# A change to a kernel

A Trainium2 kernel in Tile. Each change is traced through the code before it is run; then its result is given, and at the end why.

## The inputs

From the reference program:

~~~python
kernel_name = 'mk_conv_attn_hybrid_d2_conv_nchw256_9d83c4'
~~~

The reference program's inputs, by name, type and shape:

~~~text
x: float32 [4, 256, 32, 32]
L0_conv_norm_w: float32 [256]
L0_conv_norm_b: float32 [256]
L0_conv_skip_scale: float32 [1]
L0_conv_m_inw: float32 [4, 256, 64]
L0_conv_m_convw: float32 [4, 128, 4]
L0_conv_m_convb: float32 [4, 128]
L0_conv_m_xpw: float32 [4, 36, 128]
L0_conv_m_dtw: float32 [4, 128, 4]
L0_conv_m_dtb: float32 [4, 128]
L0_conv_m_alog: float32 [4, 128, 16]
L0_conv_m_d: float32 [4, 128]
L0_conv_m_outw: float32 [4, 64, 128]
L0_conv_qdw_w: float32 [4, 64, 3]
L0_conv_qdw_b: float32 [4]
L0_conv_qpw_w: float32 [4, 4, 1]
L0_conv_qpw_b: float32 [4]
L0_conv_rdw_w: float32 [256, 1, 3]
L0_conv_rdw_b: float32 [256]
L0_conv_rpw_w: float32 [256, 256, 1]
L0_conv_rpw_b: float32 [256]
L0_conv_fdw_w: float32 [512, 1, 3]
L0_conv_fdw_b: float32 [512]
L0_conv_fpw_w: float32 [256, 512, 1]
L0_conv_fpw_b: float32 [256]
L0_conv_lc_w: float32 [256, 1, 3]
L0_conv_lc_b: float32 [256]
L0_conv_attn_inw: float32 [768, 256]
L0_conv_attn_inb: float32 [768]
L0_conv_attn_outw: float32 [256, 256]
L0_conv_attn_outb: float32 [256]
L0_conv_lgn_w: float32 [256]
L0_conv_lgn_b: float32 [256]
L0_conv_fc_w: float32 [256, 512]
L0_conv_fc_b: float32 [256]
L0_conv_dwc_w: float32 [256, 1, 3, 3]
L0_conv_dwc_b: float32 [256]
L0_conv_proj_w: float32 [256, 256]
L0_conv_proj_b: float32 [256]
L1_attn_Wq: float32 [256, 256]
L1_attn_bq: float32 [256]
L1_attn_Wk: float32 [256, 256]
L1_attn_bk: float32 [256]
L1_attn_Wv: float32 [256, 256]
L1_attn_bv: float32 [256]
L1_ffn_gate_w: float32 [256, 16]
L1_ffn_gate_b: float32 [16]
L1_ffn_w1: float32 [16, 256, 512]
L1_ffn_w2: float32 [16, 256, 512]
L1_ffn_w3: float32 [16, 512, 256]
~~~

## The kernel

This version passes the check below. Parts that the changes do not touch are left out, as marked.

~~~python
import contextlib
import numpy as np
import concourse.bacc as bacc
import concourse.bass as bass
import concourse.tile as tile
from concourse import mybir
from concourse.bass_utils import run_bass_kernel_spmd
F32 = mybir.dt.float32
BF16 = mybir.dt.bfloat16
AF = mybir.ActivationFunctionType
ALU = mybir.AluOpType
AX = mybir.AxisListType
PSUM = bass.MemoryType.PSUM
B, C, HH, WW = 4, 256, 32, 32
N = HH * WW
NP = N + 2
P = 128
CT = C // P
NT = N // P
NB, DM, DIN, DS, DTR, K = 4, 64, 128, 16, 4, 4
NH, HD = 8, 32
NE, HID = 16, 512
DB, XL = P // DS, K - 1
# ... lines 24 to 30 left out
EPS = 1e-5
QSCALE = 1.0 / HD**0.5
# ... lines 33 to 43 left out
def _pack(i):
# ... lines 45 to 49 left out
    def cols(a):
# ... lines 51 to 99 left out
    pick = np.zeros((3, 32 // DB, DB, 32 // DB, DS, DB), np.float32)
# ... lines 101 to 103 left out
    grp = np.kron(np.eye(16, dtype=np.float32), np.full((8, 8), 1.0 / (8 * N), np.float32))
# ... lines 105 to 120 left out
        self.keys = [("bank", id(self))]
        self.ops = []
class Plan:
    LATENCY = {"PE": 250, "DVE": 130, "ACT": 150, "POOL": 150, "SP": 100}
    def __init__(self):
        self.main, self.fill, self.low = {}, {}, {}
        self.writer, self.readers = {}, {}
        self.banks, self.position, self.count = [], -1, 0
        self.group, self.side = None, None
    def bank(self):
        bank = Bank()
        self.alive = getattr(self, "alive", [])
        self.alive.append(bank)
        return bank
    @contextlib.contextmanager
    def beside(self, first, last, low=False):
        self.group, self.side = [], self.low if low else self.fill
        yield
        for i, op in enumerate(self.group):
            op["at"] = first + (last - first) * i / len(self.group)
        self.group = None
    def add(self, engine, ns, emit, reads=(), writes=(), bank=None, take=False, give=False, pos=None, lag=0):
        reads, writes = list(reads), list(writes)
        banks = bank if isinstance(bank, list) else [] if bank is None else [bank]
        for bank in banks:
            (reads if give or engine != "PE" else writes).extend(bank.keys)
        deps = []
        for k in reads:
            if k in self.writer:
                deps.append(self.writer[k])
        for k in writes:
            deps.extend(self.readers.get(k, ()))
            if k in self.writer:
                deps.append(self.writer[k])
        op = dict(
            engine=engine, ns=ns, emit=emit, deps=deps, banks=banks, take=take, give=give, pos=pos, lag=lag,
            end=None, at=None, n=self.count,
        )
        self.count += 1
        for bank in banks:
            bank.ops.append(op)
        for k in reads:
            self.readers.setdefault(k, []).append(op)
        for k in writes:
            self.writer[k], self.readers[k] = op, []
        if self.group is None:
            self.main.setdefault(engine, []).append(op)
        else:
            self.group.append(op)
            self.side.setdefault(engine, []).append(op)
        return op
    def run(self):
        time = dict.fromkeys(self.LATENCY, 0.0)
        free = [0.0] * len(self.banks)
        taken = {"main": 0, "fill": 0, "low": 0}
        kinds = {"main": self.main, "fill": self.fill, "low": self.low}
# ... lines 177 to 180 left out
        def start(op, kind):
# ... lines 182 to 186 left out
            if op["take"]:
                n = len(op["banks"])
                open_ = sorted(f for f in free if f is not None)
                most = 3 if kind == "main" else 2 if kind == "fill" or not self.main.get("PE") else 1
# ... lines 191 to 193 left out
                todo, seen = [o for bank in op["banks"] for o in bank.ops], {op["n"]}
# ... lines 195 to 212 left out
        while left:
            choices = []
            for e in time:
                m = best(self.main.get(e, ()), "main", 6, lambda op: True)
                f = best(self.fill.get(e, ()), "fill", 40, lambda op: op["at"] <= self.position)
                low = best(self.low.get(e, ()), "low", 40, lambda op: op["at"] <= self.position)
                if m is None or f is None:
                    pick, kind = (f, "fill") if m is None else (m, "main")
                else:
                    late = self.position - f[1]["at"]
                    if e == "PE":
# ... lines 224 to 226 left out
                    else:
                        is_main = True
                    pick, kind = (m, "main") if is_main else (f, "fill")
                if low is not None and (pick is None or low[0] + (0 if e == "DVE" and kind == "fill" else low[1]["ns"]) <= pick[0] + 100):
                    pick, kind = low, "low"
                if pick is not None:
                    choices.append((pick[0], pick[1]["n"], e, kind, pick[1]))
            if not choices:
                nxt = [op["at"] for k in ("fill", "low") for ops in kinds[k].values() for op in ops if op["at"] > self.position]
                assert nxt, "the plan has a circle"
                self.position = min(nxt)
                continue
            t, _, e, kind, op = min(choices, key=lambda c: c[:2])
            for bank in op["banks"] if op["take"] else ():
                i = min((f, i) for i, f in enumerate(free) if f is not None)[1]
                free[i] = None
                bank.t, bank.i, bank.kind = self.banks[i], i, kind
                taken[kind] += 1
            op["emit"]()
            op["end"] = t + op["ns"] + op["lag"]
            time[e] = t + op["ns"]
            for bank in op["banks"] if op["give"] else ():
                free[bank.i] = op["end"] + self.LATENCY[e]
                taken[bank.kind] -= 1
            if op["pos"] is not None:
                self.position = max(self.position, op["pos"])
            kinds[kind][e].remove(op)
            left -= 1
        self.time = time
def body(tc, g, out):
    nc = tc.nc
    act, mm = nc.scalar.activation, nc.tensor.matmul
    ts, tt, stt = nc.vector.tensor_scalar, nc.vector.tensor_tensor, nc.vector.scalar_tensor_tensor
    HALVES = (slice(0, 512), slice(512, 1024))
    def pool(name, bufs, **kw):
        return tc.tile_pool(name=name, bufs=bufs, **kw)
    with pool("const", 1) as cp, pool("dram", 1, space=bass.MemoryType.DRAM) as drp, contextlib.ExitStack() as late:
        def load(name, shape, src=None, where=None):
            t = (where or cp).tile(shape, F32, tag=name, name=name)
            nc.sync.dma_start(out=t, in_=g[name] if src is None else src)
            return t
        cst = load("const", [P, 7 * P - DB + NE + TT + NTILE + 1])
        ident, grp, avg = cst[:, 0:P], cst[:, P : 2 * P], cst[:, 2 * P : 3 * P]
        c0 = 3 * P
        iota = cst[:, c0 : c0 + NE]
        before, ones = cst[:, c0 + NE : c0 + NE + P], cst[:, c0 + NE + P : c0 + NE + 2 * P]
        c0 += NE + 2 * P
        tok2, itile, ipart = cst[:, c0 : c0 + TT], cst[:, c0 + TT : c0 + TT + NTILE], cst[:, c0 + TT + NTILE : c0 + TT + NTILE + 1]
        strip = cst[:, c0 + TT + NTILE + 1 :]
        vec = load("vec", [P, VCOLS])
        def V(name, j=0, n=1):
            return vec[:, VOFF[name] + j : VOFF[name] + j + n]
        eps = cp.tile([P, 1], F32, tag="eps", name="eps")
# ... lines 280 to 318 stand in the diff
            t = xmp.tile([P, CT, XL + N + 1], F32, tag=f"xm{b}", name=f"xm{b}")
            nc.gpsimd.memset(t[:, :, 0:XL], 0.0)
            nc.gpsimd.memset(t[:, :, XL + N :], 0.0)
            XM.append(t)
        NJ = DIN // DB
        order = [(nb, b) for b in range(B) for nb in range(NB)]
        NBLK = NJ * len(order)
        with pool("mconst", 1) as mc, pool("front", 1) as fp, pool("dts", 2, space=bass.MemoryType.DRAM) as dsp, pool(
            "mps", 1, space=PSUM
        ) as mps:
            m_cu = mc.tile([P, CT, K, DIN], F32, tag="m_cu", name="m_cu")
            m_wdt = mc.tile([P, NB, DIN], F32, tag="m_wdt", name="m_wdt")
            pick = mc.tile([96, 32 // DB, P], BF16, tag="pick", name="pick")
            aneg = mc.tile([P, NB * DS], F32, tag="aneg", name="aneg")
            def block(nb, b):
                q0 = (nb % 2) * DM
                return slice(q0, q0 + DM), XM[b][q0 : q0 + DM, nb // 2]
            def big():
                return mps.tile([P, N], F32, tag="mm", name="mm")
            def front(n):
                nb, b = order[n]
                rows_in, xb = block(nb, b)
                r = state[n] = {}
                def project(part):
                    if part == 0:
                        r["pu"] = big()
                    h = HALVES[part // 2]
                    for k in range(part % 2 * 2, part % 2 * 2 + 2):
                        mm(r["pu"][:, h], m_cu[rows_in, nb // 2, k], xb[:, k + h.start : k + h.stop], start=k == 0, stop=k == K - 1)
                def silu():
                    r["u"] = fp.tile([P, N], F32, tag="u", name="u", bufs=3)
                    act(r["u"], r["pu"], AF.Silu, bias=V("convb", nb), scale=1.0)
                def project_dt():
                    r["pdt"] = big()
                    for h in HALVES:
                        mm(r["pdt"][:, h], m_wdt[:, nb, :], r["u"][:, h], start=True, stop=True)
                def exps():
                    e = r["e"] = fp.tile([P, N], F32, tag="e", name="e")
                    dt = r["dt"] = fp.tile([P, N], F32, tag="dt", name="dt")
                    act(e, r["pdt"], AF.Abs, bias=V("dtb", nb), scale=1.0)
                    act(dt, r["pdt"], AF.Relu, bias=V("dtb", nb), scale=1.0)
                    act(e, e, AF.Exp, scale=-1.0)
                    act(r["pdt"], e, AF.Identity, bias=one, scale=1.0)
                def rest():
                    stt(r["e"], r["pdt"], -1.0, r["e"], ALU.add, ALU.subtract)
                def log():
                    act(r["pdt"], r["pdt"], AF.Ln)
                    nc.gpsimd.tensor_tensor(r["dt"], r["dt"], r["e"], ALU.subtract)
                def dt_out():
                    tt(r["dt"], r["dt"], r["pdt"], ALU.add)
                    r["ds"] = dsp.tile([NJ, DB, N], F32, tag="ds", name="ds")
                    nc.sync.dma_start(out=r["ds"].rearrange("j d n -> (j d) n"), in_=r["dt"])
                def times_u():
                    nc.gpsimd.tensor_tensor(r["e"], r["dt"], r["u"], ALU.mult)
                def part1():
                    p = r["parts"] = fp.tile([P, 3, N], BF16, tag="parts", name="parts")
                    nc.scalar.copy(p[:, 0], r["e"])
                    nc.gpsimd.tensor_tensor(r["e"], r["e"], p[:, 0], ALU.subtract)
                def part2():
                    p = r["parts"]
                    nc.scalar.copy(p[:, 1], r["e"])
                    nc.gpsimd.tensor_tensor(p[:, 2], r["e"], p[:, 1], ALU.subtract)
                def turn():
                    dq = dsp.tile([P, 3, N], BF16, tag="dq", name="dq")
                    nc.sync.dma_start(out=dq, in_=r["parts"])
                    U = r["U"] = fp.tile([96, 4, N], BF16, tag="U", name="U", bufs=2)
                    for q in range(3):
                        nc.sync.dma_start(out=U[32 * q : 32 * q + 32], in_=dq.rearrange("(t c) q n -> q c t n", c=32)[q])
                def spread(c):
                    p = big()
                    for h in HALVES:
                        mm(p[:, h], m_bc[:, nb, c * P : (c + 1) * P], r["u"][:, h], start=True, stop=True)
                    t = r["BC"[c]] = fp.tile([P, N], F32, tag=f"bc{c}", name=f"bc{c}", bufs=2)
                    nc.scalar.copy(t, p)
                return [(i - 5, lambda i=i: project(i)) for i in range(4)] + [
                    (-1, silu), (0, project_dt), (1, exps), (3, rest), (4, log), (5, dt_out), (6, times_u),
                    (8, part1), (8, lambda: spread(0)), (9, lambda: spread(1)), (10, part2), (11, turn),
                ]
            def gate(n):
                nb, b = order[n]
                rows_in, xb = block(nb, b)
                p = big()
                for h in HALVES:
                    mm(p[:, h], m_in[rows_in, nb // 2, DIN:], xb[:, XL + h.start : XL + h.stop], start=True, stop=True)
                state[n]["sz"] = fp.tile([P, N], F32, tag="sz", name="sz")
                act(state[n]["sz"], p, AF.Silu)
            def gated(n):
                nb, b = order[n]
                u = state[n]["u"]
                stt(u, u, V("dd", nb), state[n]["pY"], ALU.mult, ALU.add)
                nc.gpsimd.tensor_tensor(u, u, state[n]["sz"], ALU.mult)
            def project_out(n):
                nb, b = order[n]
                rows_out, xb = block(nb, b)
                po = state[n]["po"] = big()
                for h in HALVES:
                    mm(po[rows_out, h], m_out[:, nb, :], state[n]["u"][:, h], start=True, stop=True)
            def store(n):
                nb, b = order[n]
                rows_out, xb = block(nb, b)
# ... lines 419 to 476 stand in the diff
            fpw = load("fpw", [P, 2 * CT, C])
            inw = load("inw", [P, CT, 3 * C])
            outw = load("outw", [P, CT, C])
            fcw = load("fcw", [P, 2 * CT, C])
            projw = load("projw", [P, CT, C])
            wq, wk, wv = (load(n, [P, CT, C]) for n in ("wq", "wk", "wv"))
            gw = load("gw", [P, CT, NE])
            rows = load("rows", [P, 2 * C + NE], g["rows"].partition_broadcast(P))
            with pool("scan", 4) as sp, pool("yps", 1, space=PSUM) as yps, pool("dps", 2, space=PSUM) as dps:
                dAs, dBus, hss = {}, {}, {}
                def fetch(t):
                    if t < NBLK:
                        dAs[t] = sp.tile([P, N], F32, tag="dA", name="dA", bufs=5)
                        nc.sync.dma_start(out=dAs[t], in_=state[t // NJ]["ds"][t % NJ].unsqueeze(0).to_broadcast([DS, DB, N]))
                def decay(t):
                    if t < NBLK:
                        c = order[t // NJ][0] * NJ + t % NJ
                        act(dAs[t], dAs[t], AF.Exp, scale=aneg[:, c : c + 1])
                def select(t):
                    if t < NBLK:
                        j = t % NJ
                        dBus[t] = dps.tile([P, N], F32, tag="dBu", name="dBu")
                        for h in HALVES:
                            mm(dBus[t][:, h], pick[:, j % 4], state[t // NJ]["U"][:, j // 4, h], start=True, stop=True)
                def add_up(t):
                    if 0 <= t < NBLK:
                        r, j, hs = state[t // NJ], t % NJ, hss.pop(t)
                        if j == 0:
                            r["pY"] = yps.tile([P, N], F32, tag="y", name="pY")
                        for h in HALVES:
                            mm(r["pY"][:, h], strip[:, P - DB - j * DB : 2 * P - DB - j * DB], hs[:, h], start=j == 0, stop=j == NJ - 1)
                with tc.manual_schedule():
                    for t in range(4):
                        fetch(t)
                    for t in range(3):
                        decay(t)
                    for t in range(2):
                        select(t)
                    for t in range(NBLK + 9):
                        n, j = t // NJ, t % NJ
                        if t < NBLK:
                            r = state[n]
                            dBu = dBus.pop(t)
                            tt(dBu, dBu, r["B"], ALU.mult)
                            hs = hss[t] = sp.tile([P, N], F32, tag="hs", name="hs")
                            nc.vector.tensor_tensor_scan(hs, dAs.pop(t), dBu, 0.0, ALU.mult, ALU.add)
                            nc.gpsimd.tensor_tensor(hs, hs, r["C"], ALU.mult)
                        if j == 2 and n > 0:
                            gated(n - 1)
                        select(t + 2)
                        add_up(t - 2)
                        fetch(t + 4)
                        decay(t + 3)
                        for ahead in (1, 2):
                            if n + ahead < len(order):
                                for i, step in fronts[n + ahead]:
                                    if i == j - (ahead - 1) * NJ:
                                        step()
# ... lines 535 to 538 left out
                        if n < len(order) and j == 10:
                            gate(n)
        X = [t[:, :, XL : XL + N] for t in XM]
        plan = Plan()
# ... lines 543 to 547 left out
        with pool("sets", 1) as wp, pool("work", 1) as kp, pool("ps2", 1, space=PSUM) as ps:
            sets, wbufs = [], []
            for s in range(2):
                both = [wp.tile([P, 2 * CT * n], F32, tag=f"b{s}{j}", name=f"b{s}{j}") for j, n in enumerate((N, NP))]
                bufs = [t.rearrange("p (j k n) -> p j k n", j=2, k=CT)[:, j] for t in both for j in range(2)]
# ... lines 553 to 555 left out
                for t in bufs[2:]:
                    nc.gpsimd.memset(t[:, :, 0:1], 0.0)
                    nc.gpsimd.memset(t[:, :, NP - 1 : NP], 0.0)
                sets.append(bufs)
            XI = (HH + 2) * (WW + 2)
            misc = kp.tile([P, N + XI + NP], F32, tag="misc", name="misc")
            rstd, q12 = misc[:, :N], misc[:96, N + XI :]
            xi = misc[:, N : N + XI].rearrange("p (a b) -> p a b", a=HH + 2)
            nc.gpsimd.memset(misc[:, N:], 0.0)
            wbufs.append(misc[:, : 2 * CT * HID + HID // P * C])
# ... lines 566 to 572 left out
            S = [ps.tile([P, N], F32, tag=f"s{i}", name=f"s{i}") for i in range(2)]
            plan.banks = [ps.tile([P, 512], F32, tag=f"k{i}", name=f"k{i}") for i in range(4)]
# ... lines 575 to 577 left out
            def BK(b, j, ks=range(CT), hs=range(2)):
                return [(b % 2, j, k, h) for k in ks for h in hs]
            def keys_of(b, j):
                return lambda ks=range(CT), hs=range(2): BK(b, j, ks, hs)
            def KX(b, ks=range(CT), hs=range(2)):
                return [("x", b, k, h) for k in ks for h in hs]
            add = plan.add
            def taps(b, dst, dkeys, src, skeys, wname, bname, k):
                add("DVE", 810, lambda: ts(dst, src[:, 1 : 1 + N], V(wname, 3 * k + 1), V(bname, k), ALU.mult, ALU.add), skeys, dkeys)
                for o in (0, 2):
                    add(
                        "DVE", 1270, lambda o=o: stt(dst, src[:, o : o + N], V(wname, 3 * k + o), dst, ALU.mult, ALU.add),
                        skeys + dkeys, dkeys,
                    )
            def matmuls(bank, w, m, parts, h, keys):
                for i in range(0, len(parts), 2):
                    def emit(i=i):
                        for k in (i, i + 1):
                            mm(bank.t, w[:, k, m * P : (m + 1) * P], parts[k][:, HALVES[h]], start=k == 0, stop=k == len(parts) - 1)
                    add("PE", 1720, emit, keys[i] + keys[i + 1], (), bank, take=i == 0)
            def prepare():
                bank = plan.bank()
                def bias():
                    for m in range(CT):
                        for k in range(CT):
                            mm(bank.t[:, m : m + 1], fcw[:, CT + k, m * P : (m + 1) * P], V("outb", k), start=k == 0, stop=k == CT - 1)
                add("PE", 600, bias, ["fcw"], (), bank, take=True)
                add("DVE", 150, lambda: tt(fcb, bank.t[:, 0:2], V("fc_b", 0, 2), ALU.add), (), ["fcb"], bank, give=True)
                banks = [plan.bank() for _ in range(CT)]
                def fold():
                    for i in range(CT):
                        for k in range(CT):
                            mm(banks[i].t[:, 0:C], outw[:, k, i * P : (i + 1) * P], fcw[:, CT + k, :], start=k == 0, stop=k == CT - 1)
                add("PE", 1800, fold, ["fcw"], (), banks, take=True)
                for i in range(CT):
                    add("DVE", 400, lambda i=i: nc.vector.tensor_copy(fcw[:, CT + i, :], banks[i].t[:, 0:C]), (), ["fcw"], banks[i], give=True)
                def centre():
                    nc.vector.tensor_reduce(wmean, fcw, AX.X, ALU.add)
                    ts(wmean, wmean, 1.0 / C, None, ALU.mult)
                    tt(fcw, fcw, wmean.unsqueeze(2).to_broadcast([P, 2 * CT, C]), ALU.subtract)
                add("DVE", 2600, centre, ["fcw"], ["fcw"])
                mean = plan.bank()
                add("PE", 300, lambda: mm(mean.t[:, 0:2], avg, fcb, start=True, stop=True), ["fcb"], (), mean, take=True)
                def centre_bias():
                    for m in range(CT):
                        tt(fcb, fcb, mean.t[:, m : m + 1].to_broadcast([P, CT]), ALU.subtract)
                add("DVE", 300, centre_bias, ["fcb"], ["fcb"], mean, give=True)
                pb = plan.bank()
                def proj_bias():
                    for m in range(CT):
                        for k in range(CT):
                            mm(pb.t[:, m : m + 1], projw[:, k, m * P : (m + 1) * P], V("norm_b", k), start=k == 0, stop=k == CT - 1)
# ... lines 630 to 633 left out
            def ahead_of(b):
# ... lines 635 to 641 left out
                for h in range(2):
# ... lines 643 to 647 left out
                    def shifted(h=h, bank=bank):
                        for j in range(3):
                            rows_j, c0 = slice(32 * j, 32 * j + NB), HALVES[h].start + 2 - j
                            act(
                                q12[rows_j, c0 : c0 + 512], bank.t[rows_j], AF.Identity,
                                bias=V("qdw_b")[rows_j] if j == 1 else 0.0, scale=1.0,
# ... lines 654 to 669 left out
                    add("POOL", 2350, lambda k=k: nc.gpsimd.tensor_tensor(X[b][:, k], X[b][:, k], buf[1][:, k], ALU.mult), BK(b, 1, [k]), KX(b, [k]))
# ... lines 671 to 681 left out
                xs, xm2 = mid(b, 3), mid(b, 2)
# ... lines 683 to 692 left out
                parts = mid(b, 1) + mid(b, 0)
# ... lines 694 to 701 left out
                for m in range(2 * CT):
                    for h in range(2):
# ... lines 704 to 706 left out
                        add(
                            "ACT", 580, lambda m=m, h=h, j=j, k=k, bank=bank: act(
                                mid(b, j)[k][:, HALVES[h]], bank.t, AF.Identity,
                                bias=inbq[:, m : m + 1] if m < CT else V("inb", m), scale=QSCALE if m < CT else 1.0,
# ... lines 711 to 728 left out
            def attention(n):
                per = 2 * CT * NT
                def where(n):
# ... lines 732 to 745 left out
                            "DVE", 1220, lambda i=i, u=u: nc.vector.tensor_reduce(nms[u], S[i], AX.X, ALU.max, negate=True),
# ... lines 747 to 754 left out
                def turn(i):
                    b, qt, k, two = where(n - 1)
                    u, m = (2 * (n - 1) + i) % 4, (n - 1) // 2 % 2
                    for half in range(2):
# ... lines 759 to 764 left out
                        dst = pTs[m][half][:, 2 * two + i]
                        on_act = half == 0 or (i == 1 and n % 2 == 0)
                        add(
                            "ACT" if on_act else "DVE", 580 if on_act else 690,
                            lambda dst=dst, bank=bank, on_act=on_act: (nc.scalar.copy if on_act else nc.vector.tensor_copy)(dst, bank.t),
                            (), [("pT", m, half, two, i)], bank, give=True,
                        )
                def weigh():
# ... lines 773 to 785 left out
                    dst = mid(b, 2)[k][:, qt * P : (qt + 1) * P]
                    keys = BK(b, 2, [k], [qt // 4])
# ... lines 788 to 797 left out
            def normalised(parts, keys, sq, sqkeys, r, rkey, groups, last=False):
                for hs in groups:
                    cols = slice(HALVES[hs[0]].start, HALVES[hs[-1]].stop)
# ... lines 801 to 803 left out
                    banks = {h: plan.bank() for h in hs}
                    def var(hs=hs, banks=banks):
                        for h in hs:
                            for k in range(CT):
                                mm(banks[h].t, avg, sq[k][:, HALVES[h]], start=k == 0, stop=k == CT - 1)
                    add("PE", 1720 * n, var, sqkeys(hs=hs), (), list(banks.values()), take=True)
                    def first(hs=hs, cols=cols, banks=banks):
                        for h in hs:
                            act(r[:, HALVES[h]], banks[h].t, AF.Ln, bias=eps, scale=1.0)
                        act(r[:, cols], r[:, cols], AF.Exp, scale=-0.5)
                    add("ACT", 2600 + 1150 * n, first, [k for x in banks.values() for k in x.keys], [rkey])
                    tmp = sq[0]
# ... lines 816 to 828 left out
            def after_of(b):
# ... lines 830 to 846 left out
                parts = [X[b][:, k] for k in range(CT)] + oT
                for h in range(2):
                    for m in range(CT):
                        bank = plan.bank()
                        keys = [KX(b, [k], [h]) + ["fcw"] for k in range(CT)] + [BK(b, 2, [k], [h]) for k in range(CT)]
# ... lines 852 to 878 left out
                for k in range(CT):
# ... lines 880 to 885 left out
                    for j in range(9):
                        def conv(k=k, j=j):
                            d3 = xd[k].rearrange("p (h w) -> p h w", h=HH)
                            src = xi[:, j // 3 : j // 3 + HH, j % 3 : j % 3 + WW]
# ... lines 890 to 895 left out
                for h in range(2):
                    bank = plan.bank()
                    def mean(h=h, bank=bank):
                        for k in range(CT):
                            mm(bank.t, avg, xd[k][:, HALVES[h]], start=k == 0, stop=k == CT - 1)
# ... lines 901 to 937 left out
            def centred(src, skeys, dst, dkeys, hs):
                for h in hs:
                    bank = plan.bank()
                    def mean(h=h, bank=bank):
                        for k in range(CT):
                            mm(bank.t, avg, src[k][:, HALVES[h]], start=k == 0, stop=k == CT - 1)
# ... lines 944 to 949 left out
            def v_of(b):
                t, keys = homes[b]["v"]
                return (lambda j: t[j // HT][:, j % HT * C : (j % HT + 1) * C]), (lambda j: keys([j // HT]))
            def l1_before(b):
# ... lines 954 to 957 left out
                for what, w, bias in (("q", wq, "bq"), ("k", wk, "bk")):
                    dst, dk = home[what]
# ... lines 960 to 968 left out
                for u in range(NT // 2):
# ... lines 970 to 976 left out
                    dst = homes[b]["v"][0][u // 2][:, u % 2 * 2 * C : (u % 2 + 1) * 2 * C].rearrange("p (t c) -> p t c", c=C)
# ... lines 978 to 982 left out
            def l1_attention(i):
# ... lines 984 to 992 left out
                        "DVE", 1220, lambda: nc.vector.tensor_reduce(nms[i % 8], S[i % 2], AX.X, ALU.max, negate=True),
# ... lines 994 to 999 left out
                if 0 <= i - 1 < B * NT:
                    u = (i - 1) % 2
                    for half in range(2):
# ... lines 1003 to 1008 left out
                        dst = pTs[0][0][:, 2 * u + half]
# ... lines 1010 to 1037 left out
            def l1_after(b, half):
# ... lines 1039 to 1086 left out
                def weights():
                    tt(sm, m1, m2, ALU.add)
                    nc.vector.reciprocal(sm, sm)
                    for c, m in enumerate((m1, m2)):
                        ts(pairs[:, c, :, 0], tok2[:, bt], 0.5, None, ALU.mult)
                        tt(pairs[:, c, :, 1], m, sm, ALU.mult)
# ... lines 1093 to 1135 left out
            NM = EROWS // TS
# ... lines 1137 to 1142 left out
            def tile_tables(is_early):
# ... lines 1144 to 1146 left out
                cols = kp.tile([P, 6, NE], F32, tag=f"cols{tag}", name=f"cols{tag}")
# ... lines 1148 to 1150 left out
                cnt, ntl, end, first, full, left = (cols[:, j] for j in range(6))
# ... lines 1152 to 1304 left out
                        "DVE", 420, lambda xT=xT, px=px: nc.vector.tensor_copy(xT, px.t[:, 0 : CT * TS].rearrange("p (k t) -> p k t", k=CT)),
# ... lines 1306 to 1429 left out
~~~

## The check

Each version is built for the chip and then run in the instruction-level simulator with its race detector on. The run must end, and the outputs must be finite and agree with the reference within bounds. A version can fail by a data race, a semaphore race, a deadlock, NaN or inf, wrong values, a read of memory that it has not written, or a refusal by the build. The simulator fills memory that was never written with NaN and refuses most reads of bytes that still belong to an earlier tile. Tile gives a tile its slot at its first write; tiles of one tag take their slots in the order in which the code first writes them, while other ready work may be reordered; a deadlock over slots is found when the kernel is built.

## Change 1, to the kernel above

~~~diff
--- before.py
+++ after.py
@@ -280,39 +280,11 @@
         nc.vector.memset(eps, EPS)
         one = cp.tile([P, 1], F32, tag="one", name="one")
         nc.vector.memset(one, 1.0)
-        def rsqrt(r, var, tmp):
-            act(r, var, AF.Ln, bias=eps, scale=1.0)
-            act(r, r, AF.Exp, scale=-0.5)
-            stt(tmp, r, -0.5, r, ALU.mult, ALU.mult)
-            stt(tmp, var, EPS, tmp, ALU.add, ALU.mult)
-            stt(r, tmp, 1.5, r, ALU.add, ALU.mult)
-        def layernorm(wp, ps, src, dst, tag="cm", bufs=None):
-            pm = ps.tile([P, N], F32, tag="big", name="pm")
-            for h in HALVES:
-                for k in range(CT):
-                    mm(pm[:, h], avg, src[k][:, h], start=k == 0, stop=k == CT - 1)
-            xc = wp.tile([P, CT, N], F32, tag=tag, name="xc", bufs=bufs)
-            sq = wp.tile([P, CT, N], F32, tag=tag, name="sq", bufs=bufs)
-            for k in range(CT):
-                tt(xc[:, k], src[k], pm, ALU.subtract)
-                act(sq[:, k], xc[:, k], AF.Square)
-            pv = ps.tile([P, N], F32, tag="big", name="pv")
-            for h in HALVES:
-                for k in range(CT):
-                    mm(pv[:, h], avg, sq[:, k, h], start=k == 0, stop=k == CT - 1)
-            r = wp.tile([P, N], F32, tag="rstd", name="r", bufs=1)
-            rsqrt(r, pv, sq[:, 0])
-            for k in range(CT):
-                nc.gpsimd.tensor_tensor(dst[k], xc[:, k], r, ALU.mult)
         table = drp.tile([NE * EROWS, 2], F32, tag="table", name="table")
         tokens = drp.tile([B * N, C], F32, tag="tokens", name="tokens")
         acc = drp.tile([B * N + P, C], F32, tag="acc", name="acc")
         gst = cp.tile([P, 6, B * CT], F32, tag="gst", name="gst")
         sums, nmean, ssq, grstd, gtmp, gvar = (gst[:, j] for j in range(6))
-        def groupnorm(dst, x, b):
-            for k in range(CT):
-                j = b * CT + k
-                ts(dst[k], x[:, k], nmean[:, j : j + 1], grstd[:, j : j + 1], ALU.add, ALU.mult)
         xmp = late.enter_context(pool("xm", 1))
         XM = []
         for b in range(B):
@@ -419,58 +391,192 @@
                 xb = xb[:, XL : XL + N]
                 stt(xb, xb, V("skip")[rows_out], state[n]["po"][rows_out], ALU.mult, ALU.add)
             state = {}
-            with pool("lnA", 1) as wp, pool("lnAps", 2, space=PSUM) as ps:
-                def load_x(b):
-                    t = wp.tile([P, CT, N], F32, tag="xs", name="xs", bufs=3)
-                    nc.sync.dma_start(out=t, in_=g["x"][b].rearrange("(t p) n -> p t n", p=P))
-                    return t
-                xs = [load_x(0)]
+            with pool("lnA", 1) as wp, pool("lnAps", 1, space=PSUM) as ps:
+                pre = Plan()
+                pre.banks = [ps.tile([P, 512], F32, tag=f"k{i}", name=f"k{i}") for i in range(5)]
+                add = pre.add
+                pg = ps.tile([P, B, 2, CT], F32, tag="pg", name="pg")
+                xs = [wp.tile([P, CT, N], F32, tag=f"xs{b}", name=f"xs{b}") for b in range(B)]
+                sqs = [wp.tile([P, CT, N], F32, tag=f"sq{i}", name=f"sq{i}") for i in range(2)]
+                roots = [wp.tile([P, N], F32, tag=f"r{i}", name=f"r{i}") for i in range(2)]
+                for k in range(CT):
+                    nc.sync.dma_start(out=xs[0][:, k], in_=g["x"][0, k * P : (k + 1) * P])
                 m_in = load("m_in", [P, CT, 2 * DIN], where=mc)
-                convr = wp.tile([P, CT, K, DIN], F32, tag="xc", name="convr", bufs=3)
-                nc.sync.dma_start(out=convr[:, :, :, :], in_=g["convr"])
+                convr = sqs[1][:, 0].rearrange("p (k c n) -> p k c n", k=CT, c=K)
+                nc.sync.dma_start(out=convr, in_=g["convr"])
                 m_xp = load("m_xp", [DTR, NB, DIN], where=mc)
                 m_dt = load("m_dt", [DTR, NB, DIN], where=mc)
-                m_bc = load("m_bc", [P, NB, 2 * P], where=mc)
                 pickf = wp.tile([96, 32 // DB, P], F32, tag="pickf", name="pickf")
                 nc.sync.dma_start(out=pickf, in_=g["pick"].rearrange("k (j p) -> k j p", j=32 // DB))
+                m_bc = load("m_bc", [P, NB, 2 * P], where=mc)
+                for b in range(1, B):
+                    nc.sync.dma_start(out=xs[b], in_=g["x"][b].rearrange("(t p) n -> p t n", p=P))
                 m_out = load("m_out", [P, NB, DM], where=mc)
+                def XS(b, ks=range(CT), hs=range(2)):
+                    return [("xs", b, k, h) for k in ks for h in hs]
+                def SQ(b, ks=range(CT), hs=range(2)):
+                    return [("sq", b % 2, k, h) for k in ks for h in hs]
+                def XN(b, ks=range(CT), hs=range(2)):
+                    return [("xn", b, k, h) for k in ks for h in hs]
+                def small_root(r, v, tmp):
+                    ts(v, v, EPS, None, ALU.add)
+                    nc.vector.tensor_copy(r, v.bitcast(mybir.dt.int32))
+                    ts(tmp.bitcast(mybir.dt.int32), r, -0.5, float(0x5F3759DF), ALU.mult, ALU.add)
+                    for i in range(3):
+                        a, c = (tmp, r) if i % 2 == 0 else (r, tmp)
+                        stt(c, a, -0.5, a, ALU.mult, ALU.mult)
+                        stt(c, v, 1.0, c, ALU.mult, ALU.mult)
+                        stt(c, c, 1.5, a, ALU.add, ALU.mult)
                 def normalise(b):
-                    x, cols = xs[b], slice(b * CT, (b + 1) * CT)
-                    nc.vector.tensor_reduce(sums[:, cols], x, AX.X, ALU.add)
-                    pg = ps.tile([P, 2, CT], F32, tag="pg", name="pg", bufs=1)
-                    mm(pg[:, 0], grp, sums[:, cols], start=True, stop=True)
-                    ts(nmean[:, cols], pg[:, 0], -1.0, None, ALU.mult)
+                    x, sq, r = xs[b], sqs[b % 2], roots[b % 2]
+                    cols = slice(b * CT, (b + 1) * CT)
+                    mine = [("gn", b)]
                     for k in range(CT):
                         j = b * CT + k
-                        junk = wp.tile([P, N], F32, tag="junk", name="junk")
-                        act(junk, x[:, k], AF.Square, bias=nmean[:, j : j + 1], scale=1.0, accum_out=ssq[:, j : j + 1])
-                    mm(pg[:, 1], grp, ssq[:, cols], start=True, stop=True)
-                    nc.vector.tensor_copy(gvar[:, cols], pg[:, 1])
-                    rsqrt(grstd[:, cols], gvar[:, cols], gtmp[:, cols])
-                    both_k = [x[:, k] for k in range(CT)]
-                    groupnorm(both_k, x, b)
+                        add("DVE", 1170, lambda k=k, j=j: nc.vector.tensor_reduce(sums[:, j : j + 1], x[:, k], AX.X, ALU.add), XS(b, [k]), [("sum", b, k)])
+                    add("PE", 350, lambda: mm(pg[:, b, 0], grp, sums[:, cols], start=True, stop=True), [("sum", b, k) for k in range(CT)], mine)
+                    add("DVE", 160, lambda: ts(nmean[:, cols], pg[:, b, 0], -1.0, None, ALU.mult), mine, mine)
+                    for k in range(CT):
+                        j = b * CT + k
+                        add(
+                            "ACT", 1350, lambda k=k, j=j: act(sq[:, k], x[:, k], AF.Square, bias=nmean[:, j : j + 1], scale=1.0, accum_out=ssq[:, j : j + 1]),
+                            mine + XS(b, [k]), SQ(b, [k]) + [("ssq", b, k)],
+                        )
+                    add("PE", 350, lambda: mm(pg[:, b, 1], grp, ssq[:, cols], start=True, stop=True), [("ssq", b, k) for k in range(CT)], mine)
+                    def scale():
+                        nc.vector.tensor_copy(gvar[:, cols], pg[:, b, 1])
+                        small_root(grstd[:, cols], gvar[:, cols], gtmp[:, cols])
+                    add("DVE", 2100, scale, mine, mine)
+                    for k in range(CT):
+                        j = b * CT + k
+                        add(
+                            "DVE", 820, lambda k=k, j=j: ts(x[:, k], x[:, k], nmean[:, j : j + 1], grstd[:, j : j + 1], ALU.add, ALU.mult),
+                            mine + XS(b, [k]), XS(b, [k]),
+                        )
+                    for h in range(2):
+                        bank = pre.bank()
+                        def mean(h=h, bank=bank):
+                            for k in range(CT):
+                                mm(bank.t, avg, x[:, k, HALVES[h]], start=k == 0, stop=k == CT - 1)
+                        add("PE", 1720, mean, XS(b, hs=[h]), (), bank, take=True)
+                        for k in range(CT):
+                            add(
+                                "DVE", 690, lambda k=k, h=h, bank=bank: tt(x[:, k, HALVES[h]], x[:, k, HALVES[h]], bank.t, ALU.subtract),
+                                XS(b, [k], [h]), XS(b, [k], [h]), bank, give=k == CT - 1,
+                            )
+                    for h in range(2):
+                        for k in range(CT):
+                            add("ACT", 580, lambda k=k, h=h: act(sq[:, k, HALVES[h]], x[:, k, HALVES[h]], AF.Square), XS(b, [k], [h]), SQ(b, [k], [h]))
+                    banks = [pre.bank() for h in range(2)]
+                    def var():
+                        for h in range(2):
+                            for k in range(CT):
+                                mm(banks[h].t, avg, sq[:, k, HALVES[h]], start=k == 0, stop=k == CT - 1)
+                    add("PE", 3440, var, SQ(b), (), banks, take=True)
+                    def first():
+                        for h in range(2):
+                            act(r[:, HALVES[h]], banks[h].t, AF.Ln, bias=eps, scale=1.0)
+                        act(r, r, AF.Exp, scale=-0.5)
+                    add("ACT", 4900, first, [k for x in banks for k in x.keys], [("r", b % 2)])
+                    add("DVE", 1270, lambda: stt(sq[:, 0], r, -0.5, r, ALU.mult, ALU.mult), [("r", b % 2)], SQ(b, [0]))
+                    for h in range(2):
+                        add(
+                            "DVE", 690, lambda h=h: stt(sq[:, 0, HALVES[h]], banks[h].t, EPS, sq[:, 0, HALVES[h]], ALU.add, ALU.mult),
+                            SQ(b, [0], [h]), SQ(b, [0], [h]), banks[h], give=True,
+                        )
+                    add("DVE", 1270, lambda: stt(r, sq[:, 0], 1.5, r, ALU.add, ALU.mult), [("r", b % 2)] + SQ(b, [0]), [("r", b % 2)])
                     dst = [XM[b][:, k, XL : XL + N] for k in range(CT)]
-                    layernorm(wp, ps, both_k, dst, tag="xc", bufs=3)
                     for k in range(CT):
-                        act(dst[k], dst[k], AF.Identity, bias=V("norm_b", k), scale=V("norm_w", k))
-                tt(m_cu, m_in[:, :, 0:DIN].unsqueeze(2).to_broadcast([P, CT, K, DIN]), convr, ALU.mult)
-                pw = big()
-                for nb in range(NB):
-                    mm(pw[:, nb * DIN : (nb + 1) * DIN], m_xp[:, nb], m_dt[:, nb], start=True, stop=True)
-                nc.vector.tensor_copy(m_wdt, pw[:, 0 : NB * DIN].rearrange("p (n d) -> p n d", n=NB))
-                nc.vector.tensor_copy(pick, pickf)
-                act(aneg, V("alog", 0, NB * DS), AF.Exp)
-                ts(aneg, aneg, -1.0, None, ALU.mult)
+                        if b == 0 and k == 0:
+                            for h in range(2):
+                                add(
+                                    "DVE", 640, lambda h=h: tt(dst[0][:, HALVES[h]], x[:, 0, HALVES[h]], r[:, HALVES[h]], ALU.mult),
+                                    XS(b, [0], [h]) + [("r", 0)], XN(b, [0], [h]),
+                                )
+                                add(
+                                    "ACT", 580, lambda h=h: act(dst[0][:, HALVES[h]], dst[0][:, HALVES[h]], AF.Identity, bias=V("norm_b", 0), scale=V("norm_w", 0)),
+                                    XN(b, [0], [h]), XN(b, [0], [h]),
+                                )
+                            continue
+                        add("POOL", 2350, lambda k=k: nc.gpsimd.tensor_tensor(dst[k], x[:, k], r, ALU.mult), XS(b, [k]) + [("r", b % 2)], XN(b, [k]))
+                        add(
+                            "ACT", 1150, lambda k=k: act(dst[k], dst[k], AF.Identity, bias=V("norm_b", k), scale=V("norm_w", k)),
+                            XN(b, [k]), XN(b, [k]),
+                        )
+                def weights():
+                    def taps():
+                        tt(m_cu, m_in[:, :, 0:DIN].unsqueeze(2).to_broadcast([P, CT, K, DIN]), convr, ALU.mult)
+                    add("DVE", 1270, taps, SQ(1, [0]), ["m_cu"] + SQ(1, [0]))
+                    bank = pre.bank()
+                    def low_rank():
+                        for nb in range(NB):
+                            mm(bank.t[:, nb * DIN : (nb + 1) * DIN], m_xp[:, nb], m_dt[:, nb], start=True, stop=True)
+                    add("PE", 2000, low_rank, (), (), bank, take=True)
+                    add("DVE", 690, lambda: nc.vector.tensor_copy(m_wdt, bank.t.rearrange("p (n d) -> p n d", n=NB)), (), ["m_wdt"], bank, give=True)
+                    add("DVE", 420, lambda: nc.vector.tensor_copy(pick, pickf), (), ["pick"])
+                    add("ACT", 1540, lambda: act(aneg, V("alog", 0, NB * DS), AF.Exp), (), ["aneg"])
+                    add("DVE", 200, lambda: ts(aneg, aneg, -1.0, None, ALU.mult), ["aneg"], ["aneg"])
+                def first_front():
+                    r = state[0] = {}
+                    rows_in, xb = block(0, 0)
+                    for name, bufs, tag in (("u", 3, "u"), ("e", 1, "e"), ("dt", 1, "dt"), ("B", 2, "bc0"), ("C", 2, "bc1")):
+                        r[name] = fp.tile([P, N], F32, tag=tag, name=tag, bufs=bufs)
+                    p = r["parts"] = fp.tile([P, 3, N], BF16, tag="parts", name="parts")
+                    U = r["U"] = fp.tile([96, 4, N], BF16, tag="U", name="U", bufs=2)
+                    r["ds"] = dsp.tile([NJ, DB, N], F32, tag="ds", name="ds")
+                    dq = dsp.tile([P, 3, N], BF16, tag="dq", name="dq")
+                    u, e, dt = r["u"], r["e"], r["dt"]
+                    for h, H in enumerate(HALVES):
+                        bank = pre.bank()
+                        for part in range(2):
+                            def project(part=part, H=H, bank=bank):
+                                for k in (2 * part, 2 * part + 1):
+                                    mm(bank.t, m_cu[rows_in, 0, k], xb[:, k + H.start : k + H.stop], start=k == 0, stop=k == K - 1)
+                            add("PE", 1720, project, XN(0, [0], range(h + 1)) + ["m_cu"], (), bank, take=part == 0)
+                        add("ACT", 580 + 1280 * (h == 0), lambda H=H, bank=bank: act(u[:, H], bank.t, AF.Silu, bias=V("convb", 0), scale=1.0), (), [("u", h)], bank, give=True)
+                    pd = [pre.bank() for h in range(2)]
+                    for h, H in enumerate(HALVES):
+                        add("PE", 860, lambda h=h, H=H: mm(pd[h].t, m_wdt[:, 0, :], u[:, H], start=True, stop=True), [("u", h), "m_wdt"], (), pd[h], take=True)
+                    for h, H in enumerate(HALVES):
+                        add("ACT", 570, lambda h=h, H=H: act(e[:, H], pd[h].t, AF.Abs, bias=V("dtb", 0), scale=1.0), pd[h].keys, [("e", h)])
+                        add("ACT", 570, lambda h=h, H=H: act(dt[:, H], pd[h].t, AF.Relu, bias=V("dtb", 0), scale=1.0), pd[h].keys, [("dt", h)])
+                    for h, H in enumerate(HALVES):
+                        add("ACT", 570 + 1280 * (h == 0), lambda h=h, H=H: act(e[:, H], e[:, H], AF.Exp, scale=-1.0), [("e", h)], [("e", h)])
+                        add("DVE", 690, lambda h=h, H=H: ts(pd[h].t, e[:, H], 1.0, None, ALU.add), [("e", h)] + pd[h].keys, pd[h].keys)
+                        add("DVE", 690, lambda h=h, H=H: stt(e[:, H], pd[h].t, -1.0, e[:, H], ALU.add, ALU.subtract), pd[h].keys + [("e", h)], [("e", h)])
+                        add("POOL", 1180, lambda h=h, H=H: nc.gpsimd.tensor_tensor(dt[:, H], dt[:, H], e[:, H], ALU.subtract), [("e", h), ("dt", h)], [("dt", h)])
+                    for h, H in enumerate(HALVES):
+                        add("ACT", 580 + 1280 * (h == 0), lambda h=h: act(pd[h].t, pd[h].t, AF.Ln), pd[h].keys, pd[h].keys)
+                        add("DVE", 690, lambda h=h, H=H: tt(dt[:, H], dt[:, H], pd[h].t, ALU.add), [("dt", h)] + pd[h].keys, [("dt", h)], pd[h], give=True)
+                    add("SP", 900, lambda: nc.sync.dma_start(out=r["ds"].rearrange("j d n -> (j d) n"), in_=dt), [("dt", 0), ("dt", 1)], ["ds"], lag=2000)
+                    for h, H in enumerate(HALVES):
+                        add("DVE", 640, lambda H=H: tt(e[:, H], dt[:, H], u[:, H], ALU.mult), [("dt", h), ("u", h)], [("e", h)])
+                        add("ACT", 570, lambda H=H: nc.scalar.copy(p[:, 0, H], e[:, H]), [("e", h)], [("p", h)])
+                        add("DVE", 640, lambda H=H: tt(e[:, H], e[:, H], p[:, 0, H], ALU.subtract), [("e", h), ("p", h)], [("e", h)])
+                        add("ACT", 570, lambda H=H: nc.scalar.copy(p[:, 1, H], e[:, H]), [("e", h)], [("p", h)])
+                        add("DVE", 640, lambda H=H: tt(p[:, 2, H], e[:, H], p[:, 1, H], ALU.subtract), [("e", h), ("p", h)], [("p", h)])
+                    add("SP", 900, lambda: nc.sync.dma_start(out=dq, in_=p), [("p", 0), ("p", 1)], ["dq"], lag=2000)
+                    for q in range(3):
+                        add("SP", 900, lambda q=q: nc.sync.dma_start(out=U[32 * q : 32 * q + 32], in_=dq.rearrange("(t c) q n -> q c t n", c=32)[q]), ["dq"], [("U", q)], lag=2000)
+                    for c in range(2):
+                        for h, H in enumerate(HALVES):
+                            bank = pre.bank()
+                            add("PE", 860, lambda c=c, H=H, bank=bank: mm(bank.t, m_bc[:, 0, c * P : (c + 1) * P], u[:, H], start=True, stop=True), [("u", h)], (), bank, take=True)
+                            add("ACT", 580, lambda c=c, H=H, bank=bank: nc.scalar.copy(r["BC"[c]][:, H], bank.t), (), [("bc", c, h)], bank, give=True)
+                fronts = [front(n) for n in range(1, len(order))]
+                fronts = [None] + fronts
+                with pre.beside(-1, -1):
+                    weights()
                 normalise(0)
-                fronts = [front(n) for n in range(len(order))]
-                for _, step in fronts[0]:
-                    step()
-                for i, step in fronts[1]:
-                    if i < 0:
-                        step()
-                for b in range(1, B):
-                    xs.append(load_x(b))
-                    normalise(b)
+                first_front()
+                with pre.beside(-1, -1, low=True):
+                    for b in range(1, B):
+                        normalise(b)
+                    for i, step in fronts[1]:
+                        if i < 0:
+                            add("PE" if i < -1 else "ACT", 1720 if i < -1 else 1150, step, XN(0, [0]) + ["m_cu"], ["mm"])
+                with tc.manual_schedule():
+                    pre.run()
             qdw = load("qdw", [P, CT, 96])
             qpw = load("qpw", [96, C])
             rpw = load("rpw", [P, CT, C])
~~~

### Trace

1. Hunks in order.
 - Hunk 1 drops `rsqrt`, `layernorm`, `groupnorm`; `gst` and its six views stay.
 - Hunk 2 rebuilds pool `lnA` (`xs0..3`, `sq0..1`, `r0..1`, `pickf`) and `lnAps` (`k0..k4`, `pg`).
 - It places `convr` inside `sqs[1]`, and adds `small_root`, `normalise`, `weights` and `first_front` as `Plan` operations.
 - It runs `pre` inside `tc.manual_schedule()`, with `fronts[0]` now `None`.

2. PSUM space. `mps` has one tag `[P, N]` F32, 4 KiB, 2 banks. `lnAps` has five 2 KiB tiles plus `pg` (4·2·2·4 = 64 bytes, padded to a bank), 6 banks. The total is 8, the whole of PSUM. The scan later uses `yps` 2, `dps` 4 and `mps` 2, after `lnAps` has closed. It fits.

3. SBUF space. Old `lnA`: `xs` 3·8 KiB, `xc` 3·8, `rstd` 4, `junk` 4, `pickf` 2, so 58 KiB. New: `xs` 4·8, `sq` 2·8, roots 2·4, `pickf` 2, so 58 KiB. There is no growth.

4. Is `convr` overwritten before use? It takes `sqs[1][:, 0]`, 1024 floats = 2·4·128. `taps` reads `SQ(1, [0])` and writes it with `"m_cu"`. `weights()` is added before `normalise(1)`, whose Square writes `SQ(1, [k])`, so `add` gives the Square a dependency on `taps`. The DMA precedes the block and Tile tracks the tile. The question closes on `["m_cu"] + SQ(1, [0])`.

5. `normalise(0)` by hand. Sums for j = 0, 1 go through `grp` into `pg[:, 0, 0]`; `nmean` reads it under `mine`. Squares wait on `mine` and write `("ssq", 0, k)`; the second matmul reads both. `scale` follows, then `ts` rewrites x after the Squares, which are readers of `XS`. For b = 3 the columns are 6:8 and `sq`, `r` index 1, keyed by `b % 2`, so reuse after b = 1 is ordered by readers and writers.

 `pg` shares one bank among all b, each matmul with start. The Trainium skill's PSUM page says the first matmul flag clears bits and leaves data, and no group here spans two matmuls, so another b's column keeps its value. Engine conflicts on that bank are within one tensor, where Tile serializes.

6. `small_root`. v becomes var+eps; its bits become a float in r, and tmp's int32 view gets 0x5F3759DF − 0.5·bits. Trip 0: a=tmp, c=r; c = −0.5a², then ·v, then (c+1.5)·a. Trip 1: a=r, c=tmp. Trip 2: a=tmp, c=r. The result ends in r, which is `grstd`. The fp32 rounding near 1.6e9 only perturbs the guess, and three Newton steps remove it. Each `bitcast` is 4 bytes to 4 bytes. `gtmp` is written before it is read.

7. Layer norm. `mean` takes a bank, and two DVE subtracts read it, the k = 1 one giving it back. Could k = 1 be emitted first and the bank reused? Both wait on the same matmul, and the k = 0 scale precedes the k = 1 scale on the same engine, so k = 0 is ready no later. Ties by number are visible across engines; the inside of `best` is left out. For variance, `first` reads both banks' keys and writes `("r", b % 2)`; the stt after it reads r, and the giving stt reads `SQ(b, [0], [h])` written by that stt. So the give comes after the Ln. Each stt has at most one PSUM input, and the POOL product has only SBUF operands.

8. Halves in `first_front`. Does h = 0 read columns of the other half? k = 0..3 reads columns 0..514; with XL = 3 these are the pad and samples up to 511, half 0 only. h = 1 reads 512..1026, samples 509..1023, and `range(h + 1)` gives both keys. `block(0, 0)` uses partitions 0..63 of `XM[0][:, 0]`, written under `XN(0, [0])`. The pad was set to zero by `memset(t[:, :, 0:XL], 0.0)`.

9. Softplus chain on `pd[h]`. Abs and Relu read the bank; `ts` writes e+1 with `pd[h].keys` as writes, hence after both. stt gives (pd−1)−e; POOL subtracts it from dt; Ln writes the keys after stt, a reader. The last tt adds and gives. The old chain had the same arithmetic. `dt*u` overwrites e only after the POOL reader of `("e", h)`. Parts: copy p0, subtract, copy p1 (writes `("p", h)`, after the reader), subtract into p2. dq waits on both `("p", ·)`, and the three U loads on `"dq"`. DVE writes to PSUM are fp32, as that page requires.

10. Closures. `H`, `h`, `bank`, `k`, `j`, `c` and `q` are bound as defaults where loops rebind them. `banks`, `r`, `x`, `sq` and `cols` belong to one call of `normalise`. In `weights`, `bank` is assigned once. `r["BC"[c]]` finds keys "B" and "C", which the scan reads. `add` is reassigned to `plan.add` only after `pre.run()`.

11. Who now supplies what the scan needs? `state[0]` has u, ds, U, B, C; `pick`, `aneg`, `m_wdt` come from `weights`. `fronts[1]` steps with i < 0 are four projections and `silu`, chained by `"mm"` and reading `XN(0, [0])`, correct for nb = 1, partitions 64..127. Step 0 follows in the scan at j = 0. Tag `u` has 3 buffers and only two tiles are live here; `mm` has one tile at this stage.

12. Can the plan end in a circle? `at` and `position` are both −1, so fill and low ops are eligible. Main needs `m_cu` and `m_wdt` from fill; when no main DVE operation is ready, `m is None` selects fill. A low `var` wants two banks while `most` is 1, yet becomes 2 once main PE is empty. The tight place is `spread` taking banks while pd[1] waits: main may hold three of five, and the ACT window of 6 may not reach the `spread` copies. pd[0] is still freed by its tt, whose Abs, Exp and Ln are within reach, and pd[1] has the lower number. The further admission test, but for line 194, is left out (in lines 195 to 212), so this rests on the printed part.

13. Are the removed helpers used elsewhere? Printed later code has its own `normalised`; nothing printed calls `rsqrt`, `layernorm` or `groupnorm`. Many later lines are left out.

14. Weighing. No fault was found on data, space or operands. Tile derives the waits from the emitted order, and the keys keep that order right. The riskiest new access is `convr` living in `sqs[1]`, closed by `SQ(1, [0])` in `taps`. The remaining doubt is a planner circle over banks, then a hidden use of a removed helper. The forecast is a pass.

Verdict before the run: it passes the check (chance of passing: 80 in 100).

### Result

The version passed the check.

## Why change 1 passed

A near version read memory that it had not written, or went out of bounds:

~~~text
RuntimeError: Attempt to read data for sbuf tensor m_cu_98 (id: 15) accessed memory that's uninitialized
~~~

From that version to this one:

~~~diff
--- before.py
+++ after.py
@@ -423,10 +423,9 @@
                     nc.vector.tensor_copy(r, v.bitcast(mybir.dt.int32))
                     ts(tmp.bitcast(mybir.dt.int32), r, -0.5, float(0x5F3759DF), ALU.mult, ALU.add)
-                    for i in range(4):
+                    for i in range(3):
                         a, c = (tmp, r) if i % 2 == 0 else (r, tmp)
                         stt(c, a, -0.5, a, ALU.mult, ALU.mult)
                         stt(c, v, 1.0, c, ALU.mult, ALU.mult)
                         stt(c, c, 1.5, a, ALU.add, ALU.mult)
-                    nc.vector.tensor_copy(r, tmp) if False else None
                 def normalise(b):
                     x, sq, r = xs[b], sqs[b % 2], roots[b % 2]
@@ -448,5 +447,5 @@
                         nc.vector.tensor_copy(gvar[:, cols], pg[:, b, 1])
                         small_root(grstd[:, cols], gvar[:, cols], gtmp[:, cols])
-                    add("DVE", 2600, scale, mine, mine)
+                    add("DVE", 2100, scale, mine, mine)
                     for k in range(CT):
                         j = b * CT + k
@@ -567,8 +566,8 @@
                 fronts = [front(n) for n in range(1, len(order))]
                 fronts = [None] + fronts
+                with pre.beside(-1, -1):
+                    weights()
                 normalise(0)
                 first_front()
-                with pre.beside(-1, -1):
-                    weights()
                 with pre.beside(-1, -1, low=True):
                     for b in range(1, B):
~~~

The easiest place to break is the order in which operations are registered. `Plan.add` takes a dependency for a read only `if k in self.writer`. The projection in `first_front` reads `XN(0, [0], range(h + 1)) + ["m_cu"]`, and the writer is `taps`, added in `weights()` with `["m_cu"] + SQ(1, [0])`. Here `with pre.beside(-1, -1): weights()` stands before `first_front()`, so the projection depends on `taps`. `pre.run()` emits in dependency order (the lines of it that test `deps` are left out), and Tile then sees the write first.

The near version called `weights()` after `first_front()`. No writer of "m_cu" existed yet, so the projections got no such dependency. `deps.extend(self.readers.get(k, ()))` then made `taps` wait for them: the order was reversed on every schedule. The message names exactly that tile, `m_cu_98`, as uninitialized. "m_wdt" had the same inversion by the code; the message does not reach it.

The near version's `range(4)` did no harm: trip 3 writes `tmp` and leaves trip 2's result in `r`. The rule comes from the kernel's own planner code, confirmed by the message.

The trace in hindsight. No step is stated falsely. Steps 4 and 12 came nearest: step 4 used the registration rule for `convr` ("`weights()` is added before `normalise(1)`"), and step 12 has "Main needs `m_cu` and `m_wdt` from fill". Neither checks that `weights()` is registered before `first_front()`, the line that decides, and step 14 names `convr` in `sqs[1]` as the riskiest access instead. Recounted and right: 64 bytes for `pg`, 8 banks, 58 KiB both ways, columns 0..514 and 512..1026, the three Newton trips.

The pass settles the bank circle of step 12 and the removed helpers of step 13, both of which rested on left-out lines, as did part of step 7 on `best`. A chip run: not run.

To carry over. Where a kernel's own planner derives dependencies from read and write keys as operations are added, check for each key whose first reader needs the value that a planned operation writes that this writer is added before that reader; added later, the writer is made to wait for that reader.
